# A change to a kernel

A Trainium2 kernel in raw Bass. Each change is traced through the code before it is run; then its result is given, and at the end why.

## The inputs

From the reference program:

~~~python
kernel_name = 'mk_adj_preln_d4_adj_r2_2770e9'
~~~

The reference program's inputs, by name, type and shape:

~~~text
x: float32 [16, 512, 128]
adj: float32 [512, 512]
L0_gnn_alpha_train: float32 [512]
L0_gnn_w: float32 [128, 128]
L0_gnn_d: float32 [128]
L0_gnn_fc_in_w: float32 [128, 128]
L0_gnn_fc_in_b: float32 [128]
L1_gnn_W1: float32 [128, 128]
L1_gnn_b1: float32 [128]
L1_gnn_W2: float32 [128, 128]
L1_gnn_b2: float32 [128]
L2_gnn_W1: float32 [256, 128]
L2_gnn_b1: float32 [256]
L2_gnn_g1: float32 [256]
L2_gnn_be1: float32 [256]
L2_gnn_W2: float32 [128, 256]
L2_gnn_b2: float32 [128]
L2_gnn_g2: float32 [128]
L2_gnn_be2: float32 [128]
L3_gnn_Wg0: float32 [128, 128]
L3_gnn_bg0: float32 [128]
L3_gnn_Wg1: float32 [128, 128]
L3_gnn_bg1: float32 [128]
L3_gnn_Wih: float32 [4, 512, 128]
L3_gnn_Whh: float32 [4, 512, 128]
L3_gnn_bih: float32 [4, 512]
L3_gnn_bhh: float32 [4, 512]
~~~

## The kernel

This version passes the check below. Parts that the changes do not touch are left out, as marked.

~~~python
from contextlib import ExitStack, contextmanager
import numpy as np
import concourse.bass as bass
from concourse import mybir
F32 = mybir.dt.float32
U32 = mybir.dt.uint32
ALU = mybir.AluOpType
ACT = mybir.ActivationFunctionType
AX = mybir.AxisListType
ds = bass.ds
P = 128
NB = 16
N = 512
KB = N // P
D = 128
# ... lines 16 to 88 left out
        for part, needs in enumerate(parts):
# ... lines 90 to 131 left out
        elif kind in ("y1", "y2"):
# ... lines 133 to 159 left out
class Chain:
    def __init__(self, eng, sem):
        self.eng, self.sem, self.n = eng, sem, 0
    def go(self, ins):
        ins.then_inc(self.sem, 1)
        self.n += 1
    def step(self, ins):
        self.go(ins)
        self.wait()
    def mark(self, ins):
        self.go(ins)
        return self.n
    def need(self, n):
        self.eng.wait_ge(self.sem, n)
    def wait(self):
        if self.n:
            self.eng.wait_ge(self.sem, self.n)
    def restart(self):
        self.wait()
        self.eng.sem_clear(self.sem)
        self.n = 0
# ... lines 181 to 186 left out
def build(nc, t, out):
    with ExitStack() as ctx:
# ... lines 189 to 192 left out
        X = sb("X", [P, NB, KB, D])
        H = sb("H", [P, NB, KB, D])
        C = sb("C", [P, NB * N])
        Ct = C[:, :].rearrange("p (b n) -> p b n", b=NB)
        Cn = C[:, :].rearrange("p (b k d) -> p b k d", b=NB, k=KB)
        WK = sb("WK", [P, 2 * KB, N])
        A = WK[:, 0:KB, :]
        below = WK[:, KB:2 * KB, :]
        adjT = sb("adjT", [P, KB, N])
# ... lines 202 to 212 left out
        x0T = sb("x0T", [P, 4, N])
        G = sb("G", [P, EULER, D])
        cols = sb("cols", [P, NCOLS])
        rows = sb("rows", [P, 4, D])
        sm = sb("sm", [P, 64, 4])
        stat = sb("stat", [P, 2, NB, 6])
        lnst = sb("lnst", [P, NB * KB, 6])
        lnmv = sb("lnmv", [P, NB * KB, 2])
        lnc = sb("lnc", [P, 4, NB * KB])
# ... lines 222 to 226 left out
        XYEG = sb("XYEG", [P, 2, KB, 4])
# ... lines 228 to 238 left out
        WT = [sb(f"WT{u}", [P, KB, D])[:, :, :] for u in range(2)]
        rsrow = sb("rsrow", [P, N])
        bn = sb("bn", [P, 16])
        ps = ctx.enter_context(nc.psum_tensor("ps", [P, 8, 512], F32))
        Hf = H[:, :, :, :].rearrange("p b k d -> p (b k d)")
# ... lines 244 to 263 left out
        HS, HS2, AG, HR, OO = (WK[:, 2 * k:2 * k + 2, :] for k in (0, 3, 1, 2, 3))
        RL = WK[:, 2:6, :]
# ... lines 266 to 271 left out
        ST = x0T[:, :, :].rearrange("p q n -> p (q n)")[:, 0:9 * (D + 1)].rearrange("p (k e) -> p k e", k=9)
        DTI = x0T[:, 3, N - D:N]
        w_of = WT
        def r_row(k):
            return (urow, qrow)[k // 4][0:1, (k % 4) * D:(k % 4 + 1) * D]
        S1 = [RR[:, 0, :], srow_u[:]] + [C[:, KB * N + KB * QUADS * ROW + m * N:KB * N + KB * QUADS * ROW + (m + 1) * N] for m in range(2)]
        minus = C[:, 3 * KB * N - P:3 * KB * N]
        def power(i, q):
# ... lines 280 to 292 stand in the diff
                 "m2_in", "m2_ps", "lt_ready", "tri_done", "table_in", "dc_loaded", "table_ps", "table_sb", "w_tile_ps", "w_tile_sb",
                 "x0_ready", "eu_ps", "eu_sb", "x_added",
                 "tri_zeroed", "d0_ps", "x_ready", "e_ready", "xm_ready", "row_ps", "coef_ps", "norm_ready", "root_ready",
# ... lines 296 to 312 stand in the diff
        cell_ready = [sem(f"cell_ready{s}") for s in range(2)]
        cell_tanh = [sem(f"cell_tanh{s}") for s in range(2)]
        hid_ready = [sem(f"hid_ready{s}") for s in range(2)]
# ... lines 316 to 320 left out
        def lstm_view(b0, nbt, p, nw, k):
            v = Ct[:, ds(b0, nbt), 0:nw * p]
# ... lines 323 to 327 left out
        table = lnst[:, :, :].rearrange("p a b -> p (a b)")
# ... lines 329 to 355 left out
        def big_of(f, lv, n=1):
# ... lines 357 to 379 left out
        def _(sp):
            for dst, src in ((A, t["adj"]), (adjT[:], t["adjT"]), (eye[:], t["eye"]), (below, t["below"]),
                             (cols[:], t["cols"]), (wts[:, 0:11, :], t["wts"]), (rows[:], t["rows"]),
                             (same[:], t["same"]), (seat[:], t["seat"])):
                sp.dma_start(dst, src).then_inc(S["loaded"], 16)
            for q in range(3):
                a, b = (0, 6, 11, 16)[q], (0, 6, 11, 16)[q + 1]
                sp.dma_start(X[:, a:b], t["x"][:, a:b]).then_inc(S["loaded"], 16)
            sp.wait_ge(S["ln_in"], 2)
            sp.dma_start(table[:, 0:NEED], t["dc"]).then_inc(S["dc_loaded"], 16)
            sp.wait_ge(S["l1_done"], NB)
            sp.dma_start(WihT, t["wih"]).then_inc(S["lstm_loaded"], 16)
            sp.dma_start(WhhT, t["whh"]).then_inc(S["lstm_loaded"], 16)
            for b in range(0, NB, 4):
                sp.wait_ge(S["out_ready"], b + 4)
                sp.dma_start(out[:, b:b + 4], X[:, b:b + 4]).then_inc(S["stored"], 16)
            sp.wait_ge(S["stored"], 16 * 4)
        @block.tensor
        def _(pe):
# ... lines 399 to 401 left out
            pe.wait_ge(S["loaded"], 16 * LOADS)
# ... lines 403 to 412 left out
            mm(ps[:, 4, 0:D], W["wT"], urow[:, 0:D], start=True, stop=True).then_inc(S["m2_ps"], 1)
# ... lines 414 to 455 left out
            def tile_part(t, part):
# ... lines 457 to 482 left out
                else:
                    stage = int(kind[1])
# ... lines 485 to 584 left out
            def vectors_turned(lv):
                w = width(lv)
                pe.wait_ge(S["vx_ready"] if w < P else S["v_ready"], min(lv, LOCAL - 2) + 1 if w < P else lv + 1)
# ... lines 588 to 594 left out
                m.then_inc(S["vt_ps"], 1)
            def vectors_update(lv):
                pe.wait_ge(S["vt_sb"], lv + 1)
# ... lines 598 to 612 left out
            def merge(lv):
# ... lines 614 to 621 left out
                    vectors_update(lv - 1)
                if lv < LEVELS - 1:
                    pe.wait_ge(S["fl_in"], lv + 1)
                    pe.wait_ge(S["mu_ready"], NEWTON * lv + 1)
# ... lines 626 to 631 stand in the diff
            m.then_inc(S["es_ps"], 1)
            for lv in range(LEVELS):
                merge(lv)
            vectors_turned(LEVELS - 1)
            pe.wait_ge(S["vt_sb"], LEVELS)
# ... lines 637 to 646 left out
            with pe.Fori(0, LOCAL) as l:
# ... lines 648 to 685 left out
            pe.wait_ge(S["ln_out"], NB)
            with pe.Fori(0, NB // 2) as i:
                for s in range(2):
                    pe.wait_ge(S["st1"], 2 * i + s + 1)
# ... lines 690 to 693 left out
                for s in range(2):
                    pe.wait_ge(S["agg_sb"], 2 * i + s + 1)
                    mm(ps[:, 4 * s + 1, :], W["W1"], AG[:, s, :], start=True, stop=True).then_inc(S["h1_ps"], 1)
                for s in range(2):
                    pe.wait_ge(S["h1_sb"], 2 * i + s + 1)
                    for jb in range(KB):
                        m = mm(ps[:, 4 * s + 2, jb * P:(jb + 1) * P], HR[:, s, jb * P:(jb + 1) * P], W["W2"],
# ... lines 701 to 710 left out
            pe.wait_ge(S["ln_out"], 2 * NB)
            with pe.Fori(0, NB // 2) as i:
                for s in range(2):
                    pe.wait_ge(S["st2"], 2 * i + s + 1)
                    for nb in range(KB):
                        m = mm(ps[:, 4 * s, :], HS[:, s, nb * P:(nb + 1) * P], ahT[:, nb, :],
                               start=(nb == 0), stop=(nb == KB - 1))
                    m.then_inc(S["c_agg_ps"], 1)
                for s in range(2):
                    pe.wait_ge(S["c_agg_sb"], 2 * i + s + 1)
                    for h in range(2):
                        m = mm(ps[:, 4 * s + 1 + h, :], W[("l2W1a", "l2W1b")[h]],
                               Ct[:, ds(2 * i + s, 1), :].rearrange("p o n -> p (o n)"), start=True, stop=True)
                    m.then_inc(S["c_y_ps"], 1)
                pe.wait_ge(S["c_y_seen"], 4 * i + 4)
            with pe.Fori(0, NB // 2) as i:
                for s in range(2):
                    for h in range(2):
                        m = mm(ps[:, 4 * s + h, :], W[("l2W1a", "l2W1b")[h]],
                               Ct[:, ds(2 * i + s, 1), :].rearrange("p o n -> p (o n)"), start=True, stop=True)
                    m.then_inc(S["d_y_ps"], 1)
                for s in range(2):
                    pe.wait_ge(S["d_r_sb"], 4 * i + 2 * s + 2)
                    for h in range(2):
                        m = mm(ps[:, 4 * s + 2, :], W[("l2W2a", "l2W2b")[h]], RL[:, 2 * s + h, :],
                               start=(h == 0), stop=(h == 1))
                    m.then_inc(S["d_o_ps"], 1)
                pe.wait_ge(S["d_o_sb"], 4 * i + 4)
            with pe.Fori(0, NB // 2) as i:
                for s in range(2):
                    pe.wait_ge(S["e_sb"], 2 * i + s + 1)
                    for nb in range(KB):
# ... lines 743 to 775 stand in the diff
                turns = NB // nbt // 2
                M = nbt * nw
                if p > 1:
                    for s in range(2):
                        pe.wait_ge(hid_ready[s], base)
                for i in range(turns):
                    for k in range(p):
                        n = i * p + (base + k)
                        done = i * gates_upto(p) + (gates_before(p) + gates_upto(k))
# ... lines 785 to 790 stand in the diff
                                if k == 0:
                                    m.then_inc(gate_ps[s], 1)
                            if k > 0:
# ... lines 794 to 798 left out
            with pe.Fori(0, NB // 2) as i:
                for s in range(2):
                    pe.wait_ge(S["st4"], 2 * i + s + 1)
                    for nb in range(KB):
                        m = turn(ps[:, 4 * s, nb * P:(nb + 1) * P], HS[:, s, nb * P:(nb + 1) * P])
                    m.then_inc(S["out_ps"], 1)
                pe.wait_ge(S["out_ready"], 2 * i + 2)
        @block.gpsimd
        def _(pool):
            def stage(staged, used):
                with pool.Fori(0, NB // 2) as i:
                    for s in range(2):
                        nc.gpsimd.tensor_copy(HS[:, s, :].rearrange("p (k d) -> p k d", k=KB),
                                              H[:, ds(i * 2 + s, 1), :, :].rearrange("p o k d -> p (o k) d"))\
                            .then_inc(staged, 1)
                    pool.wait_ge(used, i * 2 + 2)
            ch = Chain(pool, S["pchain"])
            go, step = ch.go, ch.step
            g_ = nc.gpsimd
            pool.wait_ge(S["loaded"], 16 * LOADS)
            g_.memset(x0T[:, :, :], 0.0).then_inc(S["table_in"], 1)
# ... lines 820 to 841 left out
            def add_into_x(t_):
                g, _, i, _ = tile_of(t_)
                pool.wait_ge(S["eu_sb"], t_ + 1)
                xb = X[:, 4 * g:4 * g + 4, i, :]
                g_.tensor_tensor(xb, xb, B1[:, :, i, :], ALU.add).then_inc(S["x_added"], 1)
# ... lines 847 to 856 left out
            def merge(lv):
# ... lines 858 to 860 left out
                if lv > 0 and w // 2 < P:
                    h, n = w // 2, P // (w // 2)
                    pool.wait_ge(S["v_ready"], lv)
                    if lv > 1:
                        pool.wait_ge(S["vt_ps"], lv - 1)
                    g_.tensor_tensor(MM[:, 2, :].rearrange("p (b n t) -> p b n t", b=KB, n=n),
                                     VVf[:, 0:KB * h].rearrange("p (b t) -> p b t", b=KB).unsqueeze(2).broadcast_to([P, KB, n, h]),
                                     same[:, lv, :].rearrange("p (n t) -> p n t", n=n).unsqueeze(1).broadcast_to([P, KB, n, h]),
                                     ALU.mult).then_inc(S["vx_ready"], 1)
# ... lines 870 to 891 left out
                for it in range(NEWTON):
                    mu, mu2 = MU[it % 2], MU[(it + 1) % 2]
                    pool.wait_ge(S["mu_ready"], NEWTON * lv + it + 1)
                    if it == 0:
                        scaled(K8[:, 0:4], cn["right"], 2e-5, ALU.mult, 1.0 - 1e-5, ALU.add)
                        scaled(K8[:, 4:8], cn["right"], 2e-5, ALU.mult, -1.0 - 1e-5, ALU.add)
                        g_.tensor_tensor(grid(LEf, lv), grid(LEf, lv), col_grid(cn["gap4"], lv), ALU.mult).then_inc(S["le_ready"], 1)
# ... lines 899 to 903 left out
                    g_.tensor_tensor(Q6[:, 3, :], Q6[:, 4, :], Q6[:, 5, :], ALU.mult).then_inc(S["pq_ready"], 1)
                    g_.tensor_tensor(PM8.rearrange("p (s c) -> p s c", s=2), mu.unsqueeze(1).broadcast_to([P, 2, KB]),
                                     signs.rearrange("p (s c) -> p s c", s=2), ALU.mult).then_inc(S["pm_ready"], 1)
                    pool.wait_ge(S["lo_ready"], NEWTON * lv + it + 1)
                    product(M8, L8, K8)
                    product(mu2, L8[:, 0:4], L8[:, 4:8], ALU.subtract)
                    g_.tensor_scalar(mu2, mu2, 0.5, None, ALU.mult).then_inc(S["br_ready"], 1)
# ... lines 911 to 915 left out
                merge(lv)
            pool.wait_ge(S["ln_out"], NB)
            pool.wait_ge(S["ut_sb"], 1)
# ... lines 919 to 926 stand in the diff
                for s in range(2):
                    nc.gpsimd.tensor_copy(HS[:, s, :], Ct[:, ds(i * 2 + s, 1), :].rearrange("p o n -> p (o n)"))\
                        .then_inc(S["st4"], 1)
                pool.wait_ge(S["out_ps"], i * 2 + 2)
        @block.scalar
        def _(act):
            fn = nc.scalar.activation
# ... lines 934 to 948 stand in the diff
            fn(sm[:, 2:4, :], sm[:, 0:2, :], ACT.Sqrt).then_inc(S["pre_sqrt_out"], 1)
            def table_fill():
                act.wait_ge(S["table_in"], 1)
                fn(ST[:, 0, 0:D], W["fc"], ACT.Copy)
                fn(DTI, ident, ACT.Copy, scale=DT)
                fn(ST[:, 0, D:D + 1], wcol["fcb"], ACT.Copy).then_inc(S["table_sb"], 1)
            def table_evict(t):
                act.wait_ge(S["table_ps"], t + 1)
                for a in range((t + 1) // 3 + 1):
                    k0, k1 = 3 * a, min(3 * a + 3, t + 2)
                    m = fn(ST[:, k0:k1, :].rearrange("p k e -> p (k e)"), ps[:, 4 + a, 0:(k1 - k0) * (D + 1)], ACT.Copy)
                m.then_inc(S["table_sb"], 1)
            def table_out():
                act.wait_ge(S["table_ps"], EULER + 1)
                fn(G[:, :, :].rearrange("p k e -> p (k e)"), ps[:, 4:6, :].rearrange("p a e -> p (a e)"), ACT.Copy)
                fn(urow[0:1, :], ps[0:1, 6, :], ACT.Copy)
                fn(qrow[0:1, :], ps[0:1, 7, :], ACT.Copy).then_inc(S["table_sb"], 1)
            table_fill()
            ln_root(0)
            def w_evict(u):
                act.wait_ge(S["w_tile_ps"], u + 1)
                fn(w_of[u % 2], ps[:, 7, :].rearrange("p (k d) -> p k d", k=KB), ACT.Copy).then_inc(S["w_tile_sb"], 1)
            def euler_input(i):
                g, q, h = i // 8, i // 2 % 4, i % 2
                if i == 0:
                    act.wait_ge(S["ln_in"], 2)
                for nb in range(2 * h, 2 * h + 2):
                    c = (4 * g + q) * KB + nb
                    m = fn(B0[:, q, nb, :], X[:, 4 * g + q, nb, :], ACT.Relu, bias=lnc[:, 3, c:c + 1],
                           scale=lnc[:, 2, c:c + 1])
                m.then_inc(S["x0_ready"], 1)
            def euler_evict(t):
                g, kind, j, _ = tile_of(t)
                act.wait_ge(S["eu_ps"], t + 1)
                if kind[0] == "s":
                    if kind == "s2" and j == 0 and g > 0:
                        act.wait_ge(S["x_added"], KB * g)
                    fn(state(kind, j), ps[:, 4 + t % BANKS, :].rearrange("p (b d) -> p b d", b=4), ACT.Copy).then_inc(S["eu_sb"], 1)
                    return
                to = {"L": LM[:, j, :], "L2": L2[:, j, :], "L3": L3[:, j, :], "x0": x0T[:, j, :], "y1": QT[:, j, :], "y2": Y2[j]}[kind]
                fn(to, ps[:, 4 + t % BANKS, :], ACT.Copy).then_inc(S["eu_sb"], 1)
            def reflect(r, j, k):
# ... lines 991 to 1007 left out
                fn(sz[:, k:KB].unsqueeze(2), SI[:, k:KB, 0, 2 * j + 1:2 * j + 2], ACT.Copy, scale=PQ[:, r % 2, 2:3])
                fn(SO[:, k:KB, 2 * j + 1:2 * j + 2], SI[:, k:KB, 0, 2 * j:2 * j + 1], ACT.Copy, scale=PQ[:, r % 2, 2:3])\
# ... lines 1010 to 1012 left out
            def keep(r):
                k, j = r // P, r % PANEL
                fn(ES[:, r - 1, :], PQ[:, r % 2, 1:4], ACT.Copy, scale=-1.0)
                fn(V[:, k:KB, r - 1:r], SI[:, k:KB, 0, 2 * j:2 * j + 1], ACT.Copy).then_inc(S["saved"], 1)
            act.wait_ge(S["tri_zeroed"], 1)
            for p in range(PANELS):
                for r in panel_rows(p):
                    reflect(r, r % PANEL, r // P)
                if p < PANELS - 1:
                    k = (p + 1) * PANEL // P
                    act.wait_ge(S["sit_ps"], p + 1)
                    fn(SIT[:, k * P:N], ps[0:NS, 2, k * P:N], ACT.Copy).then_inc(S["sit_sb"], 1)
            def vectors_turned(lv):
                n = (1, 2, 4)[max(lv - TOP + 1, 0)]
                act.wait_ge(S["vt_ps"], lv + 1)
                if lv < TOP:
                    fn(MM[:, 3, :], ps[:, 2, :], ACT.Copy).then_inc(S["vt_sb"], 1)
                elif lv == TOP:
                    fn(MM[:, 2:4, :], ps[:, 2:4, :], ACT.Copy).then_inc(S["vt_sb"], 1)
                else:
                    fn(MM[:, :, :], ps[:, 0:4, :], ACT.Copy).then_inc(S["vt_sb"], 1)
            def vectors_update(lv):
                act.wait_ge(S["qn_ps"], lv + 1)
                if lv < TOP:
                    blocks16 = flat(QT[:, :, :]).rearrange("p (b n) -> p b n", n=P)[:, 0:16:5, :]
                    fn(blocks16, ps[:, 3, :].rearrange("p (b n) -> p b n", n=P), ACT.Copy).then_inc(S["qn_sb"], 1)
                else:
                    for a in range(2):
                        m = fn(QT[:, 2 * a:2 * a + 2, a * 2 * P:(a + 1) * 2 * P], ps[:, 2 + a, :].rearrange("p (r n) -> p r n", r=2), ACT.Copy)
                    m.then_inc(S["qn_sb"], 1)
            def merge(lv):
                n = KB * seats(lv)
                if lv > 0:
                    vectors_turned(lv - 1)
                act.wait_ge(S["row_ready"], 3 * lv + 3)
                fn(zrow[:, 0:n], ps[:, 1, 0:n], ACT.Copy)
# ... lines 1049 to 1054 stand in the diff
                    act.wait_ge(S["disc_ready"], lv * (NEWTON + 1) + it + 1)
# ... lines 1056 to 1061 stand in the diff
                merge(lv)
            vectors_turned(LEVELS - 1)
            act.wait_ge(S["u_ps"], 1)
            fn(U[:, :, :], ps[:, 0:4, :], ACT.Copy).then_inc(S["z_ready"], 1)
            act.wait_ge(S["x_added"], 4 * KB)
            with act.Fori(0, LOCAL) as l:
                act.wait_ge(S["y_ps"], l + 1)
                fn(XT_[:, 0:2, :], ps[:, 5:7, :], ACT.Copy).then_inc(S["y_sb"], 1)
            for n in range(KB):
                act.wait_ge(S["vtr_ps"], n + 1)
                fn(VTs, ps[:, 7, :], ACT.Copy).then_inc(S["vtr_sb"], 1)
                act.wait_ge(S["wy_ps"], n + 1)
                fn(urow[:], ps[:, 4, :], ACT.Copy).then_inc(S["wy_sb"], 1)
                act.wait_ge(S["w_ps"], n + 1)
                fn(qrow[:], ps[:, 5, :], ACT.Copy).then_inc(S["w_sb"], 1)
            act.wait_ge(S["ut_ps"], 1)
            fn(UT[:, :, :], ps[:, 0:4, :], ACT.Copy).then_inc(S["ut_sb"], 1)
            ln(1)
            with act.Fori(0, NB // 2) as i:
                for s in range(2):
                    act.wait_ge(S["agg_ps"], i * 2 + s + 1)
                    fn(AG[:, s, :], ps[:, 4 * s, :], ACT.Copy).then_inc(S["agg_sb"], 1)
                for s in range(2):
                    act.wait_ge(S["h1_ps"], i * 2 + s + 1)
                    fn(HR[:, s, :], ps[:, 4 * s + 1, :], ACT.Relu, bias=wcol["b1"]).then_inc(S["h1_sb"], 1)
            ln(2)
            with act.Fori(0, NB // 2) as i:
                for s in range(2):
                    act.wait_ge(S["c_agg_ps"], i * 2 + s + 1)
                    fn(Ct[:, ds(i * 2 + s, 1), :].rearrange("p o n -> p (o n)"), ps[:, 4 * s, :], ACT.Copy)\
                        .then_inc(S["c_agg_sb"], 1)
            act.wait_ge(S["bn1_in"], 1)
            fn(bn[:, 4:6], bn[:, 2:4], ACT.Sqrt).then_inc(S["bn1_root"], 1)
            act.wait_ge(S["bn1_in"], 2)
            with act.Fori(0, NB // 2) as i:
                for s in range(2):
                    act.wait_ge(S["d_y_ps"], i * 2 + s + 1)
                    for h in range(2):
                        fn(RL[:, 2 * s + h, :], ps[:, 4 * s + h, :], ACT.Relu, bias=bn[:, 8 + h:9 + h],
                           scale=bn[:, 6 + h:7 + h]).then_inc(S["d_r_sb"], 1)
            act.wait_ge(S["bn2_in"], 1)
            fn(bn[:, 2:3], bn[:, 1:2], ACT.Sqrt).then_inc(S["bn2_root"], 1)
            act.wait_ge(S["bn2_in"], 2)
            with act.Fori(0, NB // 2) as i:
                for s in range(2):
# ... lines 1107 to 1127 stand in the diff
                turns, M = NB // nbt // 2, nbt * nw
                for i in range(turns):
                    for k in range(p):
                        n = i * p + (base + k)
                        done = i * gates_upto(p) + (gates_before(p) + gates_upto(k))
                        for s in range(2):
                            for j, q in enumerate(gate_order(k)):
# ... lines 1135 to 1137 left out
                                fn(gates[s][:, q, 0:M], ps[:, 4 * s + q, 0:M], ACT.Tanh if q == 2 else ACT.Sigmoid,
                                   bias=lbias[:, 4 * (p - 1) + q:4 * (p - 1) + q + 1]).then_inc(gate_sb[s], 1)
# ... lines 1140 to 1143 left out
        def _(dve):
            v = nc.vector
            ch = Chain(dve, S["dchain"])
            go, step = ch.go, ch.step
            tt, ts_, stt = v.tensor_tensor, v.tensor_scalar, v.scalar_tensor_tensor
# ... lines 1149 to 1160 stand in the diff
                inv_root(lnc[:, 2, :], lnc[:, 0, :], lnc[:, 1, :], lnc[:, 3, :])
                stt(lnc[:, 3, :], lnmv[:, :, 0], -1.0, lnc[:, 2, :], ALU.mult, ALU.mult).then_inc(S["ln_in"], 1)
            def inv_root(dst, x, root, tmp):
# ... lines 1164 to 1169 left out
            dve.wait_ge(S["loaded"], 16 * LOADS)
            go(v.tensor_reduce(sm[:, 8, :], A, AX.X, ALU.add))
            go(v.tensor_reduce(sm[:, 9, :], adjT[:, :, :], AX.X, ALU.add))
            for b in range(KB):
                go(ttr(LT[:, b, :], A[:, b, :], eye[:, b, 0:N], sm[:, 10, b:b + 1]))
            ch.wait()
# ... lines 1176 to 1193 left out
            step(tt(A, A, adjT[:, :, :], ALU.add))
# ... lines 1195 to 1197 left out
            ch.wait()
# ... lines 1199 to 1218 left out
            ts_(urow[:, 0:D], W["wT"], xcol[:, 0:1], None, ALU.mult).then_inc(S["m2_in"], 1)
# ... lines 1220 to 1223 left out
            v.tensor_copy(rsrow[:], ps[:, 0, :]).then_inc(S["lt_ready"], 1)
# ... lines 1225 to 1233 left out
            ch.wait()
# ... lines 1235 to 1242 left out
            def reflect(p, r, j, k):
                nb, c, n, last = KB - k, (KB - k) * QUAD, 2 * j, j == PANEL - 1 and p < PANELS - 1
                x, next4, mask = SI[:, k:KB, 0, 2 * j], SI[:, k:KB, :, 2 * j + 2], column(below, k, r)
                y, e, xb, yb, szv = XYEG[:, r % 2, k:KB, 1], XYEG[:, r % 2, k:KB, 2], xm[:, k:KB], ymn[:, k:KB], sz[:, k:KB]
# ... lines 1247 to 1268 left out
                if nb > 1:
# ... lines 1270 to 1272 left out
                    v.tensor_reduce(y, terms, AX.X, ALU.add).then_inc(S["y_ready"], 1)
# ... lines 1274 to 1281 left out
                else:
                    both = XYEG[:, r % 2, k, :].rearrange("p (t s) -> p s t", s=2)[:, 0, :]
                    ch.need(m_prod)
                    v.tensor_reduce(y, terms, AX.X, ALU.add).then_inc(S["y_ready"], 1)
# ... lines 1286 to 1420 left out
            def merge(lv):
# ... lines 1422 to 1521 left out
                for it in range(NEWTON):
# ... lines 1523 to 1533 left out
                    else:
# ... lines 1535 to 1540 left out
                        if it == 0:
                            dve.wait_ge(S["le_ready"], lv + 1)
                        for jb in range(KB):
                            go(ttr(TTf[:, big[jb]], TTf[:, big[jb]], LEf[:, big[jb]], fsum[:, 8 + jb:9 + jb]))
                        ch.wait()
                    dve.wait_ge(S["pq_ready"], i + 1)
# ... lines 1547 to 1549 left out
                    tt(QF[:, 1:3, :], QF[:, 1:3, :], pair(UU), ALU.subtract).then_inc(S["a_ready"], 1)
                    dve.wait_ge(S["a_ready"], i + 1)
# ... lines 1552 to 1555 left out
                    ts_(cn["disc"], cn["disc"], 1e-34, None, ALU.max).then_inc(S["disc_ready"], 1)
                    dve.wait_ge(S["pm_ready"], i + 1)
                    v.copy_predicated(L8, X8.bitcast(U32), PM8).then_inc(S["lo_ready"], 1)
                    step(stt(pair(MK), twice(a), 0.0, pair(zeros_ones), ALU.is_gt, ALU.subtract))
                    dve.wait_ge(S["sqrt_ready"], lv * (NEWTON + 1) + it + 1)
                    dve.wait_ge(S["abs_ready"], i + 1)
# ... lines 1562 to 1566 left out
                    dve.wait_ge(S["br_ready"], i + 1)
# ... lines 1568 to 1570 left out
                    if it < NEWTON - 1:
                        m.then_inc(S["mu_ready"], 1)
                        dve.wait_ge(S["mu_ready"], NEWTON * lv + it + 2)
# ... lines 1574 to 1581 left out
                if lv > 0 and width(lv - 1) < P:
                    dve.wait_ge(S["vx_ready"], lv)
                elif lv > 0:
                    dve.wait_ge(S["vt_ps"], lv)
# ... lines 1586 to 1589 left out
                else:
                    for jb in range(KB):
                        go(ttr(TTf[:, big[jb]], VVf[:, big[jb]], VVf[:, big[jb]], cn["disc"][:, jb:jb + 1]))
                    ch.wait()
                ts_(cn["disc"], cn["disc"], 1e-34, None, ALU.max).then_inc(S["disc_ready"], 1)
                dve.wait_ge(S["sqrt_ready"], (lv + 1) * (NEWTON + 1))
# ... lines 1596 to 1611 left out
                tt(own, own, gone, ALU.add).then_inc(S["v_ready"], 1)
                if lv < LEVELS - 1:
                    dve.wait_ge(S["v_ready"], lv + 1)
# ... lines 1615 to 1618 left out
                    else:
                        for c in range(2):
                            go(tt(grid(TTf[:, c * nb:(c + 1) * nb], lv), grid(VVf, lv), row_grid(ps[:, c, :], lv), ALU.mult))
                        ch.wait()
# ... lines 1623 to 1661 left out
            with dve.Fori(0, NB // 2) as i:
                for s in range(2):
                    dve.wait_ge(S["o_ps"], i * 2 + s + 1)
                    tt(blk(OO[:, s, :]), blk(ps[:, 4 * s + 2, :]), rows[:, 1, :].unsqueeze(1).broadcast_to([P, KB, D]),
                       ALU.add).then_inc(S["o_sb"], 1)
                for s in range(2):
                    dve.wait_ge(S["l1_ps"], i * 2 + s + 1)
                    xb = X[:, ds(i * 2 + s, 1), :, :].rearrange("p o k d -> p (o k d)")
                    tt(xb, xb, ps[:, 4 * s + 3, :], ALU.add).then_inc(S["l1_done"], 1)
            dve.wait_ge(S["l1_done"], NB)
            ln(2)
            with dve.Fori(0, NB // 2) as i:
                for s in range(2):
                    dve.wait_ge(S["c_y_ps"], i * 2 + s + 1)
                    for h in range(2):
                        v.bn_stats(stat[:, h, ds(i * 2 + s, 1), :].rearrange("p o n -> p (o n)"), ps[:, 4 * s + 1 + h, :])\
                            .then_inc(S["c_y_seen"], 1)
            dve.wait_ge(S["c_y_seen"], 2 * NB)
            for h in range(2):
                go(v.bn_aggr(bn[:, 10 + 2 * h:12 + 2 * h], stat[:, h].rearrange("p b n -> p (b n)")))
            ch.wait()
            mean = bn[:, 10:14].rearrange("p (h n) -> p h n", h=2)[:, :, 0]
            var = bn[:, 10:14].rearrange("p (h n) -> p h n", h=2)[:, :, 1]
            ts_(bn[:, 2:4], var, EPS, None, ALU.add).then_inc(S["bn1_in"], 1)
# ... lines 1686 to 1691 left out
            tt(bn[:, 8:10], bn[:, 8:10], wcol["l2be1"], ALU.add).then_inc(S["bn1_in"], 1)
            with dve.Fori(0, NB // 2) as i:
                for s in range(2):
                    dve.wait_ge(S["d_o_ps"], i * 2 + s + 1)
                    v.bn_stats(stat[:, 0, ds(i * 2 + s, 1), :].rearrange("p o n -> p (o n)"), ps[:, 4 * s + 2, :])\
                        .then_inc(S["d_o_sb"], 1)
                    v.tensor_copy(H[:, ds(i * 2 + s, 1), :, :].rearrange("p o k d -> p (o k d)"), ps[:, 4 * s + 2, :])\
                        .then_inc(S["d_o_sb"], 1)
            dve.wait_ge(S["d_o_sb"], 2 * NB)
            step(v.bn_aggr(bn[:, 10:12], stat[:, 0].rearrange("p b n -> p (b n)")))
            ts_(bn[:, 1:2], bn[:, 11:12], EPS, None, ALU.add).then_inc(S["bn2_in"], 1)
            dve.wait_ge(S["bn2_root"], 1)
            inv_root(bn[:, 4:5], bn[:, 1:2], bn[:, 2:3], bn[:, 3:4])
            step(tt(bn[:, 4:5], bn[:, 4:5], wcol["l2g2"], ALU.mult))
            step(tt(bn[:, 5:6], bn[:, 10:11], wcol["l2b2"], ALU.add))
# ... lines 1707 to 1719 stand in the diff
                turns, M = NB // nbt // 2, nbt * nw
                for i in range(turns):
                    for k in range(p):
                        n = i * p + (base + k)
                        done = i * gates_upto(p) + (gates_before(p) + gates_upto(k))
                        for s in range(2):
# ... lines 1726 to 1731 left out
                            else:
                                tt(tmp, gi, gg, ALU.mult).then_inc(S["cell_parts"], 1)
                                dve.wait_ge(gate_sb[s], done + 3)
                                tt(ce, gf, ce, ALU.mult).then_inc(S["cell_parts"], 1)
                                dve.wait_ge(S["cell_parts"], parts_before(p) + i * (4 * (p - 1)) + 4 * (k - 1) + 2 * s + 2)
# ... lines 1737 to 1746 left out
            with dve.Fori(0, NB // 2) as i:
                for s in range(2):
                    dve.wait_ge(S["out_ps"], i * 2 + s + 1)
                    xb = X[:, ds(i * 2 + s, 1), :, :].rearrange("p o k d -> p (o k d)")
                    tt(xb, xb, ps[:, 4 * s, :], ALU.add).then_inc(S["out_ready"], 1)
# ... lines 1752 to 1798 left out
~~~

## The check

Each version is built for the chip and then run in the instruction-level simulator with its race detector on. The run must end, and the outputs must be finite and agree with the reference within bounds. A version can fail by a data race, a semaphore race, a deadlock, NaN or inf, wrong values, a read of memory that it has not written, or a refusal by the build. The simulator fills memory that was never written with NaN and refuses most reads of bytes that still belong to an earlier tile. The race detector takes semaphore waits and drains, with what follows from them, as order. Queue order serves between TensorE's matmuls and transposes, except in the row-tile case below; on another engine it does not order a compute instruction's write after an earlier compute instruction's read, whatever the distance. It also counts as data races, when nothing orders them, two engines on one PSUM bank and 32-partition quadrant, reads included; two matmuls from different row tiles of one tiling mode into one bank and quadrant; and two Pool instructions in which different Q7 cores both read or both write the same 16 partitions, the cores being counted from each operand's start partition. A wait on an engine's compute instruction covers its earlier compute instructions. Most reads of SBUF or PSUM bytes last written under another tensor's name are refused, padding included.

## Change 1, to the kernel above

~~~diff
--- before.py
+++ after.py
@@ -280,13 +280,16 @@
             return (x0T[:, q, :], QT[:, q, :], Y2[q])[i]
         def state(kind, j):
             return S1[j].rearrange("p (b d) -> p b d", b=4) if kind == "s1" else B1[:, :, j, :]
+        minus_b0, b1_sum = (x.rearrange("p k d -> p (k d)") for x in WT)
+        b0_sum, b0_agg = x0T[:, 0, :], x0T[:, 1, :]
+        TB = HS
         wcol = {k: cols[:, o:o + n] for k, (o, n) in COLS.items()}
         W = {n: wts[:, k, :] for k, n in enumerate(
             ("fcT", "wT", "W1", "W2", "l2W1a", "l2W1b", "l2W2a", "l2W2b", "Wg0", "Wg1", "fc", "M2"))}
         ident = same[:, 0, :]
         WihT = V[:, :, :]
         WhhT = QT[:, :, :]
-        names = ("loaded", "lstm_loaded", "stored", "dchain", "achain", "pchain",
+        names = ("loaded", "lstm_loaded", "stored", "dchain", "pchain",
                  "ones_ready",
                  "pre_row", "pre_sqrt_in", "pre_sqrt_out", "pre_diag", "pre_row2",
                  "ln_in", "ln_out",
@@ -296,17 +299,17 @@
                  "dots_in", "dots_ps", "y_ready", "beta_ready", "scale_ready", "zu_ready", "g_ps", "g_ready", "pivot_ps",
                  "scaled", "saved", "so_done", "sit_ps", "sot_ps", "sit_sb", "sot_sb", "panel_ps",
                  "es_in", "es_ps", "qt_zero", "tables_ready", "rhs_ready", "row_ready", "z2_sb", "fl_in", "fl_ps", "f2_ready", "sign_in", "sign_out", "idg_ready",
-                 "mu_ready", "pq_ready", "qf_ready", "a_ready", "abs_ready", "le_ready", "pm_ready", "lo_ready", "br_ready", "disc_ready", "sqrt_ready", "v_ready", "vx_ready", "vt_ps", "vt_sb",
+                 "mu_ready", "pq_ready", "a_ready", "abs_ready", "le_ready", "pm_ready", "lo_ready", "br_ready", "disc_ready", "sqrt_ready", "v_ready", "vx_ready", "vt_ps", "vt_sb",
                  "qn_ps", "qn_sb", "u_ps", "z_ready", "gram_ps", "gram_sb", "y_ps", "y_sb", "z2_ps", "x_upd", "vtr_ps", "vtr_sb",
                  "wy_ps", "wy_sb", "w_ps", "w_sb", "back_ps", "back_done", "ut_ps", "ut_sb",
                  "agg_ps", "agg_sb", "h1_ps", "h1_sb", "o_ps", "o_sb", "l1_ps", "l1_done",
-                 "c_agg_ps", "c_agg_sb", "c_y_ps", "c_y_seen", "bn1_in", "bn1_out",
-                 "d_y_ps", "d_r_sb", "d_o_ps", "d_o_sb", "bn2_in", "bn2_out",
+                 "c_agg_ps", "c_agg_sb", "c_y_ps", "c_y_seen", "bn1_in",
+                 "d_y_ps", "d_r_sb", "d_o_ps", "d_o_sb", "bn2_in",
                  "e_sb", "e_ps", "e_done",
                  "g_agg_ps", "g_agg_sb", "g_h_ps", "g_h_sb", "g_agg2_ps", "g_agg2_sb", "g_t_ps", "g_t_sb",
                  "ln_root", "alpha_sig", "bn1_root", "bn2_root", "lstm_bias",
-                 "cell_parts",
-                 "out_ps", "out_ready", "st1", "st2", "st3", "st4")
+                 "cell_parts", "bias_ps", "bias_sb", "g_t_in",
+                 "out_ps", "out_ready", "st1", "st2", "st4")
         S = {n: sem(n) for n in names}
         gate_ps = [sem(f"gate_ps{s}") for s in range(2)]
         gate_sb = [sem(f"gate_sb{s}") for s in range(2)]
@@ -626,6 +629,21 @@
                     for c in range(2):
                         m = mm(ps[:, c, 0:n], members(lv), MMf[:, c * n:(c + 1) * n], start=True, stop=True)
                     m.then_inc(S["fl_ps"], 1)
+                if lv < 3:
+                    bias_sums(lv)
+            def bias_sums(part):
+                if part > 0:
+                    pe.wait_ge(S["bias_sb"], part)
+                if part == 0:
+                    for nb in range(KB):
+                        m = mm(ps[:, 4, nb * P:(nb + 1) * P], rsrow[0:1, nb * P:(nb + 1) * P], rows[0:1, 2, :], start=True, stop=True)
+                elif part == 1:
+                    for nb in range(KB):
+                        m = mm(ps[:, 5, :], b0_sum[:, nb * P:(nb + 1) * P], adjT[:, nb, :], start=(nb == 0), stop=(nb == KB - 1))
+                else:
+                    mm(ps[:, 6, :], W["Wg1"], b0_agg, start=True, stop=False)
+                    m = mm(ps[:, 6, :], rows[0:1, 3, :], rsrow[0:1, :], start=False, stop=True)
+                m.then_inc(S["bias_ps"], 1)
             pe.wait_ge(S["es_in"], 1)
             for l in range(LOCAL):
                 m = mm(ps[:, 3, 4 * l:4 * l + 4], seat[:, l, :], small("t2"), start=True, stop=True)
@@ -743,33 +761,29 @@
                         m = turn(ps[:, 4 * s, nb * P:(nb + 1) * P], RL[:, s, nb * P:(nb + 1) * P])
                     m.then_inc(S["e_ps"], 1)
                 pe.wait_ge(S["e_done"], 2 * i + 2)
-            pe.wait_ge(S["ln_out"], 3 * NB)
-            with pe.Fori(0, NB // 2) as i:
-                for s in range(2):
-                    pe.wait_ge(S["st3"], 2 * i + s + 1)
+            for i in range(NB // 2):
+                two = [(s, 2 * i + s) for s in range(2)]
+                for s, b in two:
+                    pe.wait_ge(S["ln_out"], 2 * NB + b + 1)
                     for nb in range(KB):
-                        m = mm(ps[:, 4 * s, :], HS[:, s, nb * P:(nb + 1) * P], adjT[:, nb, :],
-                               start=(nb == 0), stop=(nb == KB - 1))
+                        m = mm(ps[:, 4 * s, :], H[:, b, nb, :], adjT[:, nb, :], start=(nb == 0), stop=(nb == KB - 1))
                     m.then_inc(S["g_agg_ps"], 1)
-                for s in range(2):
-                    pe.wait_ge(S["g_agg_sb"], 2 * i + s + 1)
+                for s, b in two:
+                    pe.wait_ge(S["g_agg_sb"], b + 1)
                     for nb in range(KB):
                         c = slice(nb * P, (nb + 1) * P)
-                        mm(ps[:, 4 * s + 1, c], RL[:, s, c], W["Wg0"], start=True, stop=False)
-                        m = mm(ps[:, 4 * s + 1, c], rsrow[0:1, c], rows[0:1, 2, :], start=False, stop=True)
+                        m = mm(ps[:, 4 * s + 1, c], RL[:, s, c], W["Wg0"], start=True, stop=True)
                     m.then_inc(S["g_h_ps"], 1)
-                for s in range(2):
-                    pe.wait_ge(S["g_h_sb"], 2 * i + s + 1)
+                for s, b in two:
+                    pe.wait_ge(S["g_h_sb"], b + 1)
                     for nb in range(KB):
-                        m = mm(ps[:, 4 * s + 2, :], HS2[:, s, nb * P:(nb + 1) * P], adjT[:, nb, :],
-                               start=(nb == 0), stop=(nb == KB - 1))
+                        m = mm(ps[:, 4 * s + 2, :], HS2[:, s, nb * P:(nb + 1) * P], adjT[:, nb, :], start=(nb == 0), stop=(nb == KB - 1))
                     m.then_inc(S["g_agg2_ps"], 1)
-                for s in range(2):
-                    pe.wait_ge(S["g_agg2_sb"], 2 * i + s + 1)
-                    mm(ps[:, 4 * s + 3, :], W["Wg1"], RL[:, 2 + s, :], start=True, stop=False)
-                    mm(ps[:, 4 * s + 3, :], rows[0:1, 3, :], rsrow[0:1, :], start=False,
-                       stop=True).then_inc(S["g_t_ps"], 1)
-                pe.wait_ge(S["g_t_sb"], 2 * i + 2)
+                for s, b in two:
+                    pe.wait_ge(S["g_agg2_sb"], b + 1)
+                    if i > 0:
+                        pe.wait_ge(S["g_t_in"], b - 1)
+                    mm(ps[:, 4 * s + 3, :], W["Wg1"], RL[:, 2 + s, :], start=True, stop=True).then_inc(S["g_t_ps"], 1)
             pe.wait_ge(S["lstm_loaded"], 32)
             base = 0
             for p, nbt, nw in LSTM_PLAN:
@@ -785,6 +799,8 @@
                         for s in range(2):
                             if done > 0:
                                 pe.wait_ge(gate_sb[s], done)
+                            if k == 0 and p == 1:
+                                pe.wait_ge(S["g_t_sb"], 2 * i + s + 1)
                             for q in gate_order(k):
                                 m = mm(ps[:, 4 * s + q, 0:M], WihT[:, p - 1, q * P:(q + 1) * P],
                                        lstm_view((i * 2 + s) * nbt, nbt, p, nw, k), start=True, stop=(k == 0))
@@ -919,8 +935,6 @@
             stage(S["st1"], S["agg_ps"])
             pool.wait_ge(S["ln_out"], 2 * NB)
             stage(S["st2"], S["c_agg_ps"])
-            pool.wait_ge(S["ln_out"], 3 * NB)
-            stage(S["st3"], S["g_agg_ps"])
             for s in range(2):
                 pool.wait_ge(hid_ready[s], UNITS)
             with pool.Fori(0, NB // 2) as i:
@@ -934,15 +948,16 @@
             def ln_root(k):
                 act.wait_ge(S["ln_in"], 2 * k + 1)
                 fn(lnc[:, 1, :], lnc[:, 0, :], ACT.Sqrt).then_inc(S["ln_root"], 1)
+            def ln_relu(b):
+                for nb in range(KB):
+                    c = b * KB + nb
+                    m = fn(H[:, b, nb, :], X[:, b, nb, :], ACT.Relu, bias=lnc[:, 3, c:c + 1], scale=lnc[:, 2, c:c + 1])
+                m.then_inc(S["ln_out"], 1)
             def ln(k):
                 ln_root(k)
                 act.wait_ge(S["ln_in"], 2 * k + 2)
                 for b in range(NB):
-                    for nb in range(KB):
-                        c = b * KB + nb
-                        m = fn(H[:, b, nb, :], X[:, b, nb, :], ACT.Relu, bias=lnc[:, 3, c:c + 1],
-                               scale=lnc[:, 2, c:c + 1])
-                    m.then_inc(S["ln_out"], 1)
+                    ln_relu(b)
             act.wait_ge(S["loaded"], 16 * LOADS)
             fn(al[:], wcol["alpha"], ACT.Sigmoid).then_inc(S["alpha_sig"], 1)
             act.wait_ge(S["pre_sqrt_in"], 1)
@@ -1049,6 +1064,8 @@
                 fn(z2row[:, 0:n], ps[:, 1, 0:n], ACT.Square).then_inc(S["z2_sb"], 1)
                 if lv > 0:
                     vectors_update(lv - 1)
+                if 0 < lv < 4:
+                    bias_sums(lv - 1)
                 for it in range(NEWTON):
                     act.wait_ge(S["a_ready"], lv * NEWTON + it + 1)
                     fn(small("absa"), QF[:, 1, :], ACT.Abs).then_inc(S["abs_ready"], 1)
@@ -1056,6 +1073,11 @@
                     fn(small("root"), small("disc"), ACT.Sqrt).then_inc(S["sqrt_ready"], 1)
                 act.wait_ge(S["disc_ready"], lv * (NEWTON + 1) + NEWTON + 1)
                 fn(small("root"), small("disc"), ACT.Sqrt).then_inc(S["sqrt_ready"], 1)
+            def bias_sums(part):
+                act.wait_ge(S["bias_ps"], part + 1)
+                if part == 0:
+                    fn(minus_b0, ps[:, 4, :], ACT.Copy, scale=-1.0)
+                fn((b0_sum, b0_agg, b1_sum)[part], ps[:, 4 + part, :], ACT.Copy).then_inc(S["bias_sb"], 1)
             act.wait_ge(S["tables_ready"], 1)
             fn(roots[:, :, 4:8], roots[:, :, 0:4], ACT.Sqrt).then_inc(S["tables_ready"], 1)
             for lv in range(LEVELS):
@@ -1107,21 +1129,27 @@
                     fn(RL[:, s, :], H[:, ds(i * 2 + s, 1), :, :].rearrange("p o k d -> p (o k d)"), ACT.Identity,
                        bias=bn[:, 5:6], scale=bn[:, 4:5]).then_inc(S["e_sb"], 1)
                 act.wait_ge(S["e_ps"], i * 2 + 2)
-            ln(3)
-            with act.Fori(0, NB // 2) as i:
-                for s in range(2):
-                    act.wait_ge(S["g_agg_ps"], i * 2 + s + 1)
+            ln_root(3)
+            act.wait_ge(S["ln_in"], 8)
+            for b in range(4):
+                ln_relu(b)
+            for i in range(NB // 2):
+                two = [(s, 2 * i + s) for s in range(2)]
+                for s, b in two:
+                    act.wait_ge(S["g_agg_ps"], b + 1)
                     fn(RL[:, s, :], ps[:, 4 * s, :], ACT.Copy).then_inc(S["g_agg_sb"], 1)
-                for s in range(2):
-                    act.wait_ge(S["g_h_ps"], i * 2 + s + 1)
-                    fn(HS2[:, s, :], ps[:, 4 * s + 1, :], ACT.Relu).then_inc(S["g_h_sb"], 1)
-                for s in range(2):
-                    act.wait_ge(S["g_agg2_ps"], i * 2 + s + 1)
+                if i > 0:
+                    for s, b in two:
+                        act.wait_ge(S["g_t_in"], b - 1)
+                        fn(Ct[:, b - 2, :], TB[:, s, :], ACT.Relu).then_inc(S["g_t_sb"], 1)
+                for b in range(2 * i + 4, min(2 * i + 6, NB)):
+                    ln_relu(b)
+                for s, b in two:
+                    act.wait_ge(S["g_agg2_ps"], b + 1)
                     fn(RL[:, 2 + s, :], ps[:, 4 * s + 2, :], ACT.Copy).then_inc(S["g_agg2_sb"], 1)
-                for s in range(2):
-                    act.wait_ge(S["g_t_ps"], i * 2 + s + 1)
-                    fn(Ct[:, ds(i * 2 + s, 1), :].rearrange("p o n -> p (o n)"), ps[:, 4 * s + 3, :], ACT.Relu)\
-                        .then_inc(S["g_t_sb"], 1)
+            for s in range(2):
+                act.wait_ge(S["g_t_in"], NB - 1 + s)
+                fn(Ct[:, NB - 2 + s, :], TB[:, s, :], ACT.Relu).then_inc(S["g_t_sb"], 1)
             base = 0
             act.wait_ge(S["lstm_bias"], 1)
             for p, nbt, nw in LSTM_PLAN:
@@ -1149,12 +1177,20 @@
             def ttr(out, a, b, acc, scale=1.0, init=0.0):
                 return v.tensor_tensor_reduce(out=out, in0=a, in1=b, scale=scale, scalar=init, op0=ALU.mult,
                                               op1=ALU.add, accum_out=acc)
+            def ln_stats(b):
+                for c in range(b * KB, (b + 1) * KB):
+                    m = ch.mark(v.bn_stats(lnst[:, c, :], X[:, b, c % KB, :]))
+                return m
+            def ln_aggr(b, stats):
+                ch.need(stats)
+                for c in range(b * KB, (b + 1) * KB):
+                    go(v.bn_aggr(lnmv[:, c, :], lnst[:, c, :]))
             def ln(k):
-                for c in range(NB * KB):
-                    go(v.bn_stats(lnst[:, c, :], X[:, c // KB, c % KB, :]))
-                ch.wait()
-                for c in range(NB * KB):
-                    go(v.bn_aggr(lnmv[:, c, :], lnst[:, c, :]))
+                stats = [ln_stats(b) for b in range(NB)]
+                for b in range(NB):
+                    ln_aggr(b, stats[b])
+                ln_factors(k)
+            def ln_factors(k):
                 ch.wait()
                 ts_(lnc[:, 0, :], lnmv[:, :, 1], EPS, None, ALU.add).then_inc(S["ln_in"], 1)
                 dve.wait_ge(S["ln_root"], k + 1)
@@ -1707,13 +1743,29 @@
             step(tt(bn[:, 5:6], wcol["l2b2"], bn[:, 5:6], ALU.subtract))
             step(tt(bn[:, 5:6], bn[:, 5:6], bn[:, 4:5], ALU.mult))
             tt(bn[:, 5:6], bn[:, 5:6], wcol["l2be2"], ALU.add).then_inc(S["bn2_in"], 1)
-            with dve.Fori(0, NB // 2) as i:
-                for s in range(2):
-                    dve.wait_ge(S["e_ps"], i * 2 + s + 1)
-                    xb = X[:, ds(i * 2 + s, 1), :, :].rearrange("p o k d -> p (o k d)")
-                    tt(xb, xb, ps[:, 4 * s, :], ALU.add).then_inc(S["e_done"], 1)
-            dve.wait_ge(S["e_done"], NB)
-            ln(3)
+            ch.restart()
+            stats = []
+            for b in range(NB + 2):
+                if b < NB:
+                    dve.wait_ge(S["e_ps"], b + 1)
+                    xb = X[:, b].rearrange("p k d -> p (k d)")
+                    tt(xb, xb, ps[:, 4 * (b % 2), :], ALU.add).then_inc(S["e_done"], 1)
+                if 0 < b < NB + 1:
+                    dve.wait_ge(S["e_done"], b)
+                    stats.append(ln_stats(b - 1))
+                if b > 1:
+                    ln_aggr(b - 2, stats[b - 2])
+            ln_factors(3)
+            for i in range(NB // 2):
+                two = [(s, 2 * i + s) for s in range(2)]
+                for s, b in two:
+                    dve.wait_ge(S["g_h_ps"], b + 1)
+                    tt(HS2[:, s, :], ps[:, 4 * s + 1, :], minus_b0, ALU.max).then_inc(S["g_h_sb"], 1)
+                for s, b in two:
+                    dve.wait_ge(S["g_t_ps"], b + 1)
+                    if i > 0:
+                        dve.wait_ge(S["g_t_sb"], b - 1)
+                    tt(TB[:, s, :], ps[:, 4 * s + 3, :], b1_sum, ALU.add).then_inc(S["g_t_in"], 1)
             dve.wait_ge(S["g_t_sb"], NB)
             base = 0
             for p, nbt, nw in LSTM_PLAN:
~~~

### Trace

1. The diff, in order.
 - Names: `minus_b0`, `b1_sum` view the two `WT` tensors; `b0_sum`, `b0_agg` view `x0T[:, 0:2]`; `TB = HS`, which is `WK[:, 0:2]`. Semaphores `achain`, `qf_ready`, `bn1_out`, `bn2_out`, `st3` go; `bias_ps`, `bias_sb`, `g_t_in` come.
 - PE merges 0 to 2 gain `bias_sums`, in banks 4, 5, 6.
 - PE graph layers: an unrolled loop reads `H` directly, drops the bias matmuls and waits on `g_t_in`; the closing `g_t_sb` wait goes.
 - PE LSTM: `g_t_sb >= 2i+s+1` is added at `k == 0 and p == 1`.
 - Pool: stage `st3` goes.
 - ACT: `ln_relu` is split out, `bias_sums` runs in merges 1 to 3, and the graph loop is pipelined.
 - DVE: `ln` is split, the e-stage add is mixed with the statistics after `ch.restart()`, and DVE evicts `g_h` and `g_t`.

2. Algebra. Does `tt(HS2, ps, minus_b0, ALU.max)` still give the hidden layer? relu(y+B0) = max(y,-B0)+B0, with B0 = rowsum x `rows[0:1, 2, :]`. The missing A·B0 must then return through Wg1. Part 0 puts B0 in bank 4, nodes on partitions and block nb at `nb*P`, which is the `g_h` layout. Part 1 gives A·B0 as [d, n]. Part 2 adds `Wg1` on that and `rows[0:1, 3, :]` x `rsrow`. The sum is `b1_sum`, added in `TB`, and ACT then applies Relu into `Ct`. The formula holds.

3. Do the `bias_sums` waits circle? PE merge(0) issues part 0 (`bias_ps`=1). ACT merge(1) evicts it before its Newton loop (`bias_sb`=1). PE merge(1) waits for `bias_sb` 1 after `vectors_update(0)`, which is what ACT needs first. Merge(2): PE part 2 waits for 2, and ACT merge(2) has evicted part 1. ACT merge(3) evicts part 2. The printed lines contain no cycle.

4. Are `WT` and `x0T` free by then? ACT's printed merge has no `euler_evict` or `w_evict`, so those writes come earlier in ACT's queue. The last PE reads of `x0T` and of `WT`, and the exact PE waits lie in left-out lines; no verdict is drawn there. DVE reads `minus_b0` and `b1_sum` after `ln_root` 4, an ACT increment later than part 2's, so those values have landed.

5. e stage on DVE. Trip b=0: `e_ps` 1, add into X[0] from bank 0. b=1: bank 4, then `e_done` 1 and statistics of block 0. b=2: bank 0, `e_done` 2, statistics 1, aggregate 0 after `ch.need(stats[0])`. b=16: `e_done` 16, statistics 15, aggregate 14. b=17: aggregate 15. `ln_factors(3)` waits for the whole chain. `restart` waits for the count before clearing; the printed lines wait on `dchain` only through DVE's own `Chain`, and all marks used afterwards are taken after the clear. `ln_in` reaches 8, as `act.wait_ge(S["ln_in"], 8)` asks. This closes.

6. H supply. ACT normalises blocks 0 to 3, then 4, 5 in trip 0, and 14, 15 in trip 5; trips 6 and 7 have empty ranges. PE trip i needs blocks 2i and 2i+1, made by trip i-2. `ln_out` starts at 2*NB=32 and PE waits for 33+b, which matches. `ln_relu` overwrites `H` after `ln_in` 8, which follows `e_ps` and thus ACT's own reads of `H`.

7. Graph loop buffers. `RL[:, s]` in trip i is written after `g_agg_ps` b+1, issued behind trip i-1's `g_h` matmuls. `RL[:, 2+s]` follows `g_agg2_ps`, issued behind trip i-1's `g_t` matmuls. `HS2` follows `g_h_ps`, behind the previous `g_agg2`. `TB`: DVE at b=2 waits for `g_t_sb` 1 and at b=15 for 14, exactly the ACT read of that slot. ACT at b=2 waits for `g_t_in` 1, and its tail for 15 and 16. No deadlock: ACT trip 1 needs `g_t_in` from trip 0, which needs only PE and ACT trip 0.

8. PSUM inside the loop. Banks 4s, 4s+1, 4s+2 are rewritten only after PE has waited on `g_agg_sb`, `g_h_sb`, `g_agg2_sb` of the preceding trip. Bank 4s+3 is guarded by `pe.wait_ge(S["g_t_in"], b - 1)`: b=2 waits for 1, b=3 for 2, b=14 for 13, b=15 for 14. Inside the loop this is right.

9. What guards banks 3 and 7 after the last trip? The readers are DVE's `tt(TB[:, s, :], ps[:, 4 * s + 3, :], b1_sum, ALU.add)` for blocks 14 (bank 3, `g_t_in` 15) and 15 (bank 7, `g_t_in` 16). The removed `pe.wait_ge(S["g_t_sb"], 2 * i + 2)` reached 16 and would have covered them. PE's final trip now waits for at most `g_t_in` 14 and `g_agg2_sb` 16. Behind `g_agg2_sb` 16, ACT itself has seen only `g_t_in` 14. So neither read 15 nor read 16 is known to PE.

10. Does the LSTM entry restore that order? Next are `lstm_loaded` 32, which comes from loads started after `l1_done`, and the first unit, with base 0 and p=1. There `done` = 0 skips `gate_sb`, and the new wait is `g_t_sb >= 1` for s=0 and `>= 2` for s=1. Those counts were reached in ACT trip 1. PE then runs `mm(ps[:, 4 * s + q, 0:M], ...)` for each q of `gate_order(0)`, with no wait between gates. For q=3 it writes bank 3, then bank 7.

11. Is q=3 in `gate_order(0)`? Its body is left out. ACT uses Tanh for `q == 2` and Sigmoid otherwise, which fits the order i, f, g, o. A first step can omit only the forget gate, q=1; the output gate, q=3, is needed for the hidden state. The write to banks 3 and 7 is therefore strongly indicated.

12. Could the data dependence on `Ct` order it anyway? The first matmul reads `Ct` block 0 (block 1 for s=1, if nbt is 1 for p=1, as the wait's index suggests); it needs nothing of blocks 14 and 15. ACT's gate work and DVE's `dve.wait_ge(S["g_t_sb"], NB)` come later and do not hold PE. So PE's write of bank 3 and DVE's read of block 14 there are unordered. The Trainium skill's PSUM page says a TensorE write and a VectorE read in one bank and quadrant collide, and that the hardware neither arbitrates nor stalls. Bank 7 has the same exposure.

13. Remaining places. Pool's `st4` writes `HS` after `hid_ready` at `UNITS`, which follows DVE's `g_t_sb` 16, so the `TB` alias is safe. `Ct` reads at later LSTM turns follow `gate_sb`, which follows all of ACT's `Ct` writes.

14. Weighing. Values, counts and progress hold in the printed lines. The fault is the loop exit: `g_t_in` 15 and 16 reach no PE wait before the first LSTM unit rewrites banks 3 and 7. It does not depend on timing, since the detector asks for an order and none exists. What remains uncertain is the left-out `gate_order` and aliases. The forecast is a data race on PSUM bank 3 between TensorE and VectorE.

Verdict before the run: it fails with a data race (chance of passing: 8 in 100).

### Result

The version failed with a data race.

~~~text
PsumBankConflict: PSUM bank conflict (core 0): DVE READ(ps) and the earlier PE WRITE(ps) both use PSUM bank 3, partitions 0-31, and nothing orders them: the earlier instruction is PE instruction #10412 and engine DVE is only synchronized with PE instructions through #10408.
Prior Instruction I-13548 :  PE Matmult out=[dt.float32@ps_set+1536:[[4096, 128], [1, 512]]] in=[dt.float32@C_set:[[8192, 128], [1, 512]], dt.float32@V_set+384:[[2048, 128], [1, 128]]] start_tensor_calc=True stop_tensor_calc=True tile_size=(128, 128) tile_position=(0, 0)  update:S[gate_ps0]++1
Current Instruction I-55928 : DVE TensorTensor wait:S[g_t_sb]>=13 out=[dt.float32@WK_set:[[4096, 128], [1, 512]]] in=[dt.float32@ps_set+1536:[[4096, 128], [1, 512]], dt.float32@WT1_set:[[512, 128], [1, 512]]] op=AluOpType.add  update:S[g_t_in]++1
~~~

## Trying a fix

Step 9 found this fault. PE #10412 writes bank 3 with the `V_set+384` weights of q=3, while DVE, waiting on `g_t_sb` 13, reads block 14 there. PE needs `g_t_in` 15 for bank 3 and 16 for bank 7; one wait at `NB` before the LSTM supplies both.

~~~diff
--- before.py
+++ after.py
@@ -785,4 +785,5 @@
                         pe.wait_ge(S["g_t_in"], b - 1)
                     mm(ps[:, 4 * s + 3, :], W["Wg1"], RL[:, 2 + s, :], start=True, stop=True).then_inc(S["g_t_ps"], 1)
+            pe.wait_ge(S["g_t_in"], NB)
             pe.wait_ge(S["lstm_loaded"], 32)
             base = 0
~~~

DVE raises `g_t_in` once per block, 16 in all, so the wait at `NB` covers both last PSUM reads before any LSTM matmul. Those DVE additions need only PE's graph matmuls and earlier `g_t_sb` counts, so no cycle forms. Banks 0 to 2 and 4 to 6 are covered by the final-trip waits. The remaining risk is a second fault in left-out LSTM lines or aliases, or wrong values that the first stop hid. Chance of passing: 86 in 100.

The patched version passed the check.

The run confirms that the wait at `NB` removes the reported race and that no fault hidden behind it fails the check; the patched version was not run on a chip. The patch cures the fault. It gives up a small overlap: the first s=0 LSTM matmuls, in banks 0, 2 and 3, now also wait for DVE's read of block 15 in bank 7, where `g_t_in` 15 would do. No further place to mend shows in the printed lines.

## Why change 1 failed

The deciding rule comes from the message and the PSUM page: two engines on one bank and quadrant need an order. In the earlier kernel `pe.wait_ge(S["g_t_sb"], 2 * i + 2)` reached 16 after the bank's reader, ACT, was done. By that page a chip does not arbitrate: an overlap raises `PSUM_COLLISION` and colliding reads mostly return wrong data. A matmul that lands first also replaces block 14's sums.

The trace in hindsight. The forecast was right, and steps 9 and 10 decided it. Step 11 inferred q=3 from a left-out `gate_order`; the message confirms it. Step 12's conditional reading of block 0 fits the message, whose operand starts at `C_set` and has 512 columns. Bank 7 has the same gap in the code, but the message names only bank 3; the patched version's wait for 16 covers both. Step 2 took the meaning of `rsrow` and step 4 left the last PE reads open; the patched version, which keeps those lines, supports both for the simulator's check.

To carry over. When a loop's closing wait on its PSUM evictions is replaced by one that lags a trip, check that the next code to write those banks is ordered after the last trip's reads, counting the semaphore to its final value.
